# Layer-normed cross-attention plus a SiLU-gated feed-forward summed over experts

A Trainium2 kernel in raw Bass, and a series of changes to it. Each change is traced through the code, then its result is given.

The kernel normalizes the query rows, projects queries, keys and values, and runs 16-head cross-attention over 8 batches in 16 slots, each covering half of one batch's heads. It then normalizes the result again and runs a gated feed-forward, adding the down projections of all experts in PSUM. Operands are split into high and low parts so that matmuls in narrower formats keep precision. Each engine has its own queue with `Fori` loops for the repeated slots and experts. Counting semaphores order the engines' sharing of the eight PSUM banks and of the SBUF buffers that are reused.

## The inputs

The reference program's inputs, by name, type and shape:

~~~text
x: float32 [8, 256, 128]
ctx_512: float32 [8, 64, 64]
L0_xattn_Wq: float32 [128, 128]
L0_xattn_bq: float32 [128]
L0_xattn_Wk: float32 [64, 128]
L0_xattn_bk: float32 [128]
L0_xattn_Wv: float32 [64, 128]
L0_xattn_bv: float32 [128]
L0_xattn_Wo: float32 [128, 128]
L0_xattn_bo: float32 [128]
L0_ffn_Wg: float32 [8, 128, 512]
L0_ffn_Wu: float32 [8, 128, 512]
L0_ffn_Wd: float32 [8, 512, 128]
~~~

## The kernel

This version passes the check below. Parts that the changes do not touch are left out, as marked.

~~~python
from contextlib import ExitStack
import concourse.bass as bass
from concourse import mybir
from concourse.alu_op_type import AluOpType as ALU
F32 = mybir.dt.float32
BF16 = mybir.dt.bfloat16
F16 = mybir.dt.float16
I32 = mybir.dt.int32
F32R = mybir.dt.float32r
ACT = mybir.ActivationFunctionType
AX = mybir.AxisListType
P = 128
EPS = 1e-5
X_SCALE = 256.0
W_TOP = 2.0 ** 13
def build(nc, x, ctx_in, Wq, bq, Wk, bk, Wv, bv, Wo, bo, Wg, Wu, Wd, out):
    B, LQ, D = x.shape
    _, LK, DC = ctx_in.shape
    E, _, F = Wg.shape
    H = 16
    DH = D // H
    SCALE = float(DH) ** -0.5
    T = LQ // P
    NT = B * T
    R = 4
    J = H // R
    PAIRS = H // 2
    VC = 2 * DH + 2
    CB = 512 // LQ
    NC = B // CB
    CH = CB * LQ
    FT = F // P
    WE = FT * P
    KT_TILES = B * LK // P
    assert D == P and 2 * LK == P and FT == 4 and CH == 512 and NT == 16
    with ExitStack() as es:
        def sb(name, shape, dt=F32):
            return es.enter_context(nc.sbuf_tensor(name, shape, dt))
        def sem(name):
            return es.enter_context(nc.semaphore(name))
# ... lines 41 to 45 left out
        wo_sb = sb("wo_sb", [P, D])
        bq_sb = sb("bq_sb", [P, 1])
        bo_sb = sb("bo_sb", [P, D])
        w32 = sb("w32", [P, 3, E, WE])
        w16 = sb("w16", [P, 6, E, WE], F16)
        w_op = sb("w_op", [P, R, 3, 32])
        wk_op = sb("wk_op", [DC + 1, R, 3, 32])
        bq_op = sb("bq_op", [P, R])
        ident_op = sb("ident_op", [P, R, 3, 32])
        ident = sb("ident", [P, P])
        k_mask = sb("k_mask", [P, J])
# ... lines 57 to 66 left out
        xbo = x_sb
        x1 = x_sb
        xh = sb("xh", [P, NC, CH], F16)
        xl = sb("xl", [P, NC, CH], F16)
        ctxT = sb("ctxT", [DC + 1, B, 2, LK])
        q_hi = sb("q_hi", [P, B - CB, LQ], F32R)
        q_lo = sb("q_lo", [P, B - CB, LQ], F32R)
        q_all = w16[:, :, :, :].rearrange("p m e f -> p (m e f)").bitcast(F32R)[:, 0:R * (B - CB) * LQ].rearrange(
            "p (r b q) -> p r b q", r=R, b=B - CB)
        k_rows = sb("k_rows", [P, R, B, LK], F32R)
        v_res = sb("v_res", [P, B, PAIRS, DH])
        v_part = [sb(f"v_part{n}", [P, B, PAIRS, VC], BF16) for n in range(3)]
        q_op = sb("q_op", [P, 2, R, LQ], F32R)
        k_op = [sb(f"k_op{i}", [P, R, J * LK], F32R) for i in range(2)]
        nmax = [sb(f"nmax{i}", [P, 2, T, J]) for i in range(2)]
        nmax_parts = [sb(f"nmax_parts{i}", [P, 2, T, 32]) for i in range(2)]
        prob = [sb(f"prob{i}", [P, 4, LQ]) for i in range(2)]
        p_hi = [sb(f"p_hi{i}", [P, 4, LQ], F16) for i in range(2)]
        p_lo = [sb(f"p_lo{i}", [P, 4, LQ], F16) for i in range(2)]
        rsum = sb("rsum", [P, T, PAIRS, 2])
        o_sb = sb("o_sb", [P, T, H, DH])
        oT = sb("oT", [P, LQ])
        wmaxe = sb("wmaxe", [P, 3, E])
        wmax = sb("wmax", [P, 3])
        wmaxd = sb("wmaxd", [3, 4])
        wexp = sb("wexp", [P, 3])
        wscale = sb("wscale", [P, 3])
        fac = sb("fac", [P, 8])
        sg = [xnT[0][:, :], xnT[1][:, :]] + [sb(f"sg{i}", [P, CH])[:, :] for i in (2, 3)]
        h32 = [prob[i // 2][:, 2 * (i % 2):2 * (i % 2) + 2, :].rearrange("p r q -> p (r q)") for i in range(4)]
        hh = [p_hi[i // 2][:, 2 * (i % 2):2 * (i % 2) + 2, :].rearrange("p r q -> p (r q)") for i in range(4)]
        hl = [p_lo[i // 2][:, 2 * (i % 2):2 * (i % 2) + 2, :].rearrange("p r q -> p (r q)") for i in range(4)]
        yT = v_res[:, :, :, :].rearrange("p b r d -> p (b r d)")
        y_sb = [sb("y_sb", [P, CH])[:, :], xn[:, 4:8, :].rearrange("p t d -> p (t d)")]
        ps = es.enter_context(nc.psum_tensor("ps", [P, 8, 512], F32))
        s_table = sem("table_loaded")
        ST_BANK, O_BANK, OT_BANK = 4, 6, 7
        XT_BANK = (6, 4, 6, 4)
        Q_BANK = (4, 5, 7, 6, 5, 7, 5)
        X2_BANK = (1, 5, 5, 5)
        U = 2 * B
        s_x = [sem(f"x_loaded{c}") for c in range(NC)]
        s_bo, s_rep = sem("bo_loaded"), sem("weight_columns_repeated")
        s_wsc = sem("weights_scaled")
        s_wme = sem("expert_weight_max")
        s_qall = [sem(f"query_rows_loaded{c}") for c in range(1, NC)]
        s_ctx, s_wq, s_small = sem("ctx_loaded"), sem("wq_loaded"), sem("small_loaded")
        s_w = [sem(f"ffn_weights_loaded{n}") for n in range(E // 2)]
        s_ident, s_cst, s_pset, s_vset, s_mask = (sem("identity_set"), sem("constants_set"), sem("operands_cleared"), sem("ones_set"),
                                                  sem("mask_set"))
        s_bq_ps, s_bqr, s_wv, s_wo = sem("bq_in_psum"), sem("bq_loaded"), sem("wv_loaded"), sem("wo_loaded")
        s_ctxT_ps, s_ctxT, s_kT_ps, s_v_ps = sem("ctxT_in_psum"), sem("ctxT_copied"), sem("kT_in_psum"), sem("v_in_psum")
        s_kh, s_kl = sem("k_hi_ready"), sem("k_lo_ready")
        s_v1, s_vr, s_v2, s_v3 = sem("v_part1"), sem("v_residue"), sem("v_part2"), sem("v_part3")
        s_bqs = sem("query_scaled")
        s_st, s_mv, s_ve, s_rstd, s_xn = sem("ln1_stats"), sem("ln1_mean_var"), sem("ln1_var_eps"), sem("ln1_rstd"), sem("ln1_rows")
        s_xnT_ps, s_xnT, s_xbo = sem("xnT_in_psum"), sem("xnT_copied"), sem("x_plus_bo")
        s_q_ps, s_qh, s_ql = sem("q_in_psum"), sem("q_hi_ready"), sem("q_lo_ready")
        s_qop = [[sem(f"q_operand_loaded{i}_{h}") for h in range(2)] for i in range(2)]
        s_kop = sem("k_operand_ready")
        s_s_ps, s_nm, s_nmh, s_nml = sem("scores_in_psum"), sem("max_ready"), sem("max_hi"), sem("max_parts")
        s_nmT_ps, s_nmT = sem("maxT_in_psum"), sem("maxT_copied")
        s_st_ps, s_p, s_ph, s_pl = sem("shifted_in_psum"), sem("prob_ready"), sem("prob_hi"), sem("prob_lo")
        s_o_ps, s_rs, s_o = sem("out_in_psum"), sem("sums_inverted"), sem("out_normed")
        s_oT_ps, s_oT, s_wo_ps, s_x1 = sem("oT_in_psum"), sem("oT_copied"), sem("wo_in_psum"), sem("x1_ready")
        s_wmax, s_wmT_ps, s_wm1, s_wd = sem("weight_max"), sem("weight_maxT_in_psum"), sem("weight_max_all"), sem("weight_max_diag")
        s_wb_ps, s_fac = sem("weight_max_in_psum"), sem("factors")
        s_wh, s_wl = sem("weights_hi"), sem("weights_lo")
        s_st2, s_mv2, s_ve2, s_rstd2, s_xn2 = sem("ln2_stats"), sem("ln2_mean_var"), sem("ln2_var_eps"), sem("ln2_rstd"), sem("ln2_rows")
        s_x2_ps, s_xh, s_xl = sem("x2T_in_psum"), sem("x2T_hi"), sem("x2T_lo")
        s_g, s_u, s_sg, s_h, s_hh, s_hl, s_d = (sem("gate_in_psum"), sem("up_in_psum"), sem("silu_ready"), sem("h_ready"),
                                                sem("h_hi"), sem("h_lo"), sem("down_added"))
        s_yT, s_y_ps, s_y, s_out = sem("yT_ready"), sem("y_in_psum"), sem("y_ready"), [sem(f"rows_stored{i}") for i in range(2)]
# ... lines 140 to 147 left out
        def _(sp):
            def rows(c):
                sp.dma_start(x_by_b[:, CB * c:CB * c + CB], x_view[:, CB * c:CB * c + CB]).then_inc(s_x[c], 16)
            def weights(e):
                for m in range(3):
                    dst = w32[:, m, e:e + 2, :]
                    if m == 2:
                        dst = dst.rearrange("p e (t d) -> p e t d", t=FT)
                    sp.dma_start(dst, w_view[m][:, e:e + 2]).then_inc(s_w[e // 2], 16)
# ... lines 157 to 159 left out
            sp.dma_start(wk_sb[DC:DC + 1, :], bk.rearrange("(a d) -> a d", a=1)).then_inc(s_small, 16)
            sp.dma_start(bq_sb[:, :], bq.rearrange("(d a) -> d a", a=1)).then_inc(s_bqr, 16)
            sp.dma_start(wq_sb[:, :], Wq).then_inc(s_wq, 16)
            rows(1)
# ... lines 164 to 179 left out
            def query_operand(b, i, h):
                sp.wait_ge(s_st_ps, b * 2 + (h - 3))
                for to, rows in ((slice(0, 64), slice(0, 64)), (slice(64, 96), slice(0, 32))):
                    sp.dma_start(q_op[to, i, 2 * h:2 * h + 2, :].bitcast(F32),
                                 q_all[rows, 2 * h:2 * h + 2, bass.ds(b - CB, 1), :].rearrange("p r a q -> p r (a q)").bitcast(F32)
                                 ).then_inc(s_qop[i][h], 16)
            def chunk_operands(b):
                for i in range(2):
                    for h in range(2):
                        query_operand(b + i, i, h)
# ... lines 190 to 208 left out
        def _(pool):
# ... lines 210 to 220 left out
            def root(c):
                pool.wait_ge(s_ve, c + 1)
                pool.tensor_tensor(rstd[:, 4 * c:4 * c + 4], vare[:, 4 * c:4 * c + 4], half_c[:, :], ALU.pow).then_inc(s_rstd, 1)
            def add_bo(c):
                pool.wait_ge(s_xn, 4 * c + 4)
                pool.tensor_tensor(xbo[:, 4 * c:4 * c + 4, :], x_sb[:, 4 * c:4 * c + 4, :],
                                   bo_sb[:, :].unsqueeze(1).to_broadcast([P, 4, D]), ALU.add).then_inc(s_xbo, 1)
# ... lines 228 to 232 left out
            def prob_low(u, h, reuse):
                pool.wait_ge(s_ph, u + 1)
                if reuse:
                    pool.wait_ge(s_o_ps, u - 1)
                pool.tensor_tensor(p_lo[h][:, :, :], prob[h][:, :, :], p_hi[h][:, :, :], ALU.subtract).then_inc(s_pl, 1)
            def key_operand(u, b, i, h):
                pool.wait_ge(s_st_ps, u - 3)
                pool.tensor_tensor(k_op[i][:, 2 * h:2 * h + 2, :].rearrange("p r (j k) -> p r j k", j=J),
                                   k_rows[:, 2 * h:2 * h + 2, bass.ds(b, 1), :].bitcast(F32).to_broadcast([P, 2, J, LK]),
                                   k_mask[:, :].unsqueeze(1).unsqueeze(3).to_broadcast([P, 2, J, LK]), ALU.mult).then_inc(s_kop, 1)
            for u in range(4):
                prob_low(u, u % 2, u >= 2)
            pool.wait_ge(s_kop, 8)
            with pool.Fori(1, U // 4 - 1) as n:
                for v in range(4):
                    prob_low(n * 4 + v, v % 2, True)
                    key_operand(n * 4 + (v + 4), n * 2 + (v // 2 + 2), v // 2, v % 2)
            prob_low(U - 4, 0, True)
            def root2(c):
                pool.wait_ge(s_ve2, c + 1)
                pool.tensor_tensor(rstd[:, 4 * c:4 * c + 4], vare[:, 4 * c:4 * c + 4], half_c[:, :], ALU.pow).then_inc(s_rstd2, 1)
            def weights_low(e):
                for m in range(3):
                    pool.wait_ge(s_wh, e * 3 + (m + 1))
                    pool.tensor_tensor(w16[:, 3 + m, bass.ds(e, 1), :], w32[:, m, bass.ds(e, 1), :], w16[:, m, bass.ds(e, 1), :],
                                       ALU.subtract).then_inc(s_wl, 1)
            root2(0)
            for u in range(U - 3, U):
                prob_low(u, u % 2, True)
            weights_low(1)
            root2(1)
            with pool.Fori(2, E) as e:
                weights_low(e)
            for c in range(2, NC):
                root2(c)
        @block.scalar
        def _(act):
            act.wait_ge(s_cst, 2)
            nc.scalar.activation(silu_c[:, :], half_c[:, :], ACT.Exp).then_inc(s_table, 1)
            act.wait_ge(s_ctxT_ps, 1)
            for m in range(2):
                nc.scalar.copy(ctxT[0:DC, :, m, :], ps[0:DC, 7, :].rearrange("p (b k) -> p b k", k=LK)).then_inc(s_ctxT, 1)
            act.wait_ge(s_wq, 16)
            nc.scalar.mul(w_op[:, :, :, :], wq_sb[:, :].rearrange("p (r a d) -> p r a d", r=R, a=1).to_broadcast([P, R, 3, 32]), SCALE).then_inc(s_bqs, 1)
            act.wait_ge(s_bq_ps, 1)
            nc.scalar.mul(bq_op[0:3 * 32, :], ps[0:3 * 32, 4, 0:R], SCALE).then_inc(s_bqs, 1)
            def key_high(r):
                act.wait_ge(s_kT_ps, r + 1)
                if r == 0:
                    act.wait_ge(s_pset, 1)
                nc.scalar.copy(k_rows[0:3 * 32, r, :, :], ps[0:3 * 32, r, :].rearrange("p (b k) -> p b k", k=LK)).then_inc(s_kh, 1)
            def rows_T(c):
                act.wait_ge(s_xnT_ps, c + 1)
                nc.scalar.copy(xnT[c % 2][:, :], ps[:, XT_BANK[c], :]).then_inc(s_xnT, 1)
            def query_high(c):
                act.wait_ge(s_q_ps, R + c)
                nc.scalar.activation(q_hi[:, CB * (c - 1):CB * c, :], ps[:, Q_BANK[R + c - 1], :].rearrange("p (b q) -> p b q", q=LQ),
                                     ACT.Identity, bias=bqs[:, 0:1]).then_inc(s_qh, 1)
            def first_query_high(r):
                act.wait_ge(s_q_ps, r + 1)
                nc.scalar.activation(q_op[0:3 * 32, :, r, :], ps[0:3 * 32, Q_BANK[r], :].rearrange("p (b q) -> p b q", q=LQ),
                                     ACT.Identity, bias=bq_op[0:3 * 32, r:r + 1]).then_inc(s_qh, 1)
            key_high(0)
            key_high(1)
            rows_T(0)
            nc.scalar.mul(bqs[:, :], bq_sb[:, :], SCALE).then_inc(s_bqs, 1)
            act.wait_ge(s_bqs, 2)
            nc.scalar.mul(wq_sb[:, :], wq_sb[:, :], SCALE).then_inc(s_bqs, 1)
            key_high(2)
            key_high(3)
            act.wait_ge(s_bqs, 4)
            for r in range(R):
                first_query_high(r)
            rows_T(1)
            act.wait_ge(s_v_ps, 1)
            act.wait_ge(s_pset, 4)
            for n in range(2):
                for j in range(2):
                    half = slice(LK * j, LK * j + LK)
                    nc.scalar.copy(v_part[0][half, 4 * n:4 * n + 4, :, DH * j:DH * j + DH].rearrange("p b r d -> p (b r) d"),
                                   ps[half, 2 + n, :].rearrange("p (r j d) -> p r j d", j=2, d=DH)[:, :, j, :]).then_inc(s_v1, 1)
            query_high(1)
            rows_T(2)
            query_high(2)
            act.wait_ge(s_vr, 4)
            for j in range(2):
                half = slice(LK * j, LK * j + LK)
                nc.scalar.copy(v_part[1][half, :, :, DH * j:DH * j + DH].rearrange("p b r d -> p (b r) d"),
                               v_res[half, :, :, :].rearrange("p b r d -> p (b r) d")).then_inc(s_v2, 1)
            def shift_rows(u, i, h):
                act.wait_ge(s_nmT_ps, u + 1)
                nc.scalar.copy(q_op[3 * 32:P, i, 2 * h:2 * h + 2, :],
                               ps[0:32, 2 * h, :].rearrange("p (r q) -> p r q", r=2)).then_inc(s_nmT, 1)
            shift_rows(0, 0, 0)
            rows_T(3)
            query_high(3)
            def exps(u, h, reuse):
                act.wait_ge(s_st_ps, u + 1)
                if reuse:
                    act.wait_ge(s_pl, u - 1)
                nc.scalar.activation(prob[h][:, :, :], ps[:, ST_BANK:ST_BANK + 2, :].rearrange("p r (t q) -> p (r t) q", t=2),
                                     ACT.Exp).then_inc(s_p, 1)
            def high_part(u, h, reuse):
                act.wait_ge(s_p, u + 1)
                if reuse:
                    act.wait_ge(s_o_ps, u - 1)
                nc.scalar.copy(p_hi[h][:, :, :], prob[h][:, :, :]).then_inc(s_ph, 1)
            def out_T(b):
                act.wait_ge(s_oT_ps, b + 1)
                nc.scalar.copy(oT[:, :], ps[:, OT_BANK, 0:LQ]).then_inc(s_oT, 1)
            def slot(u, b, v, at):
                exps(u, v % 2, at >= 2)
                if at + 1 < U:
                    shift_rows(u + 1, (v + 1) // 2 % 2, (v + 1) % 2)
                if v % 2 == 0 and at >= 4:
                    out_T(b - 2)
                high_part(u, v % 2, at >= 2)
            def rows_high(c):
                act.wait_ge(s_x2_ps, c + 1)
                nc.scalar.activation(xh[:, c, :], ps[:, X2_BANK[c], :], ACT.Copy, scale=X_SCALE).then_inc(s_xh, 1)
# ... lines 353 to 365 left out
            def weights(e):
                for m in range(3):
                    weight_high(m, e)
            def weight_high(m, e):
                act.wait_ge(s_wsc, e * 3 + (m + 1))
                nc.scalar.copy(w16[:, m, bass.ds(e, 1), :], w32[:, m, bass.ds(e, 1), :]).then_inc(s_wh, 1)
            weights(0)
            def silu(i, u):
                act.wait_ge(s_g, i + 1)
                nc.scalar.activation(sg[u], ps[:, u % 2, :], ACT.Silu, scale=fac[:, 0:1]).then_inc(s_sg, 1)
            def high(i, u):
                act.wait_ge(s_h, i + 1)
                nc.scalar.copy(hh[u], h32[u]).then_inc(s_hh, 1)
            def body(e, fresh, split=False):
                for u in range(FT):
# ... lines 381 to 388 left out
                    if split and u < 3:
                        weight_high(u, e + 1)
            body(0, True, True)
            out_T(B - 1)
            rows_high(1)
            with act.Fori(1, E - 1) as e:
                body(e, False, True)
            body(E - 1, False)
            for c in range(1, NC):
# ... lines 398 to 405 left out
        def _(dve):
            nc.vector.memset(ctxT[DC:DC + 1, :, :, :], 1.0).then_inc(s_vset, 1)
            nc.vector.memset(ones3[:, :], 1.0).then_inc(s_vset, 1)
            dve.wait_ge(s_ident, 1)
            nc.vector.tensor_copy(ident_op[:, :, :, :], ident[:, :].rearrange("p (r a d) -> p r a d", r=R, a=1).to_broadcast([P, R, 3, 32])).then_inc(s_rep, 1)
            nc.vector.tensor_reduce(k_mask[0:3 * 32, :], ident[0:3 * 32, :].rearrange("p (a j d) -> p j a d", j=J, d=DH), AX.XY, ALU.add).then_inc(s_mask, 1)
            nc.vector.tensor_reduce(k_mask[3 * 32:P, :], ident[3 * 32:P, :].rearrange("p (n c) -> p c n", c=J), AX.X, ALU.add).then_inc(s_mask, 1)
# ... lines 413 to 421 left out
            def norm_rows(c):
                dve.wait_ge(s_rstd, c + 1)
                if c >= 2:
                    dve.wait_ge(s_xnT_ps, c - 1)
                for t in range(4 * c, 4 * c + 4):
                    nc.vector.tensor_scalar(xn[:, t % 8, :], x_sb[:, t, :], mv[:, t, 0:1], rstd[:, t:t + 1], ALU.subtract, ALU.mult).then_inc(s_xn, 1)
            def key_low(r):
                dve.wait_ge(s_kh, r + 1)
                nc.vector.tensor_tensor(k_rows[64:96, r, :, :], ps[64:96, r, :].rearrange("p (b k) -> p b k", k=LK),
                                        k_rows[64:96, r, :, :].bitcast(F32), ALU.subtract).then_inc(s_kl, 1)
            def first_query_low(r):
                dve.wait_ge(s_qh, r + 1)
                nc.vector.scalar_tensor_tensor(out=q_op[32:64, :, r, :], in0=ps[32:64, Q_BANK[r], :].rearrange("p (b q) -> p b q", q=LQ),
                                               scalar=bq_op[32:64, r:r + 1], in1=q_op[32:64, :, r, :].bitcast(F32),
                                               op0=ALU.add, op1=ALU.subtract).then_inc(s_ql, 1)
            def query_low(c):
                dve.wait_ge(s_qh, R + c)
                nc.vector.scalar_tensor_tensor(out=q_lo[:, CB * (c - 1):CB * c, :], in0=ps[:, Q_BANK[R + c - 1], :].rearrange("p (b q) -> p b q", q=LQ),
                                               scalar=bqs[:, 0:1], in1=q_hi[:, CB * (c - 1):CB * c, :].bitcast(F32),
                                               op0=ALU.add, op1=ALU.subtract).then_inc(s_ql, 1)
            def key_operand(u, b, i, h, reuse):
                if reuse:
                    dve.wait_ge(s_st_ps, u - 3)
                nc.vector.tensor_tensor(k_op[i][:, 2 * h:2 * h + 2, :].rearrange("p r (j k) -> p r j k", j=J),
                                        k_rows[:, 2 * h:2 * h + 2, bass.ds(b, 1), :].bitcast(F32).to_broadcast([P, 2, J, LK]),
                                        k_mask[:, :].unsqueeze(1).unsqueeze(3).to_broadcast([P, 2, J, LK]), ALU.mult).then_inc(s_kop, 1)
# ... lines 448 to 464 left out
            def row_max(u, h):
                dve.wait_ge(s_s_ps, u + 1)
                nc.vector.tensor_reduce(nmax[h][:, :, :, :], ps[:, 2 * h:2 * h + 2, :].rearrange("p r (t j k) -> p (r t j) k", t=T, j=J),
                                        AX.X, ALU.max, negate=True).then_inc(s_nm, 1)
                dve.wait_ge(s_nm, u + 1)
                hi, lo = nmax_parts[h][:, :, :, 0:J], nmax_parts[h][:, :, :, J:2 * J]
# ... lines 471 to 482 left out
            def residual(b):
                dve.wait_ge(s_wo_ps, b + 1)
                nc.vector.tensor_tensor(x1[:, bass.ds(b * T, T), :], ps[:, OT_BANK, LQ:2 * LQ].rearrange("p (t d) -> p t d", t=T),
                                        xbo[:, bass.ds(b * T, T), :], ALU.add).then_inc(s_x1, 1)
            def weight_scale(m, e):
                nc.vector.tensor_scalar(w32[:, m, bass.ds(e, 1), :], w32[:, m, bass.ds(e, 1), :], wscale[:, m:m + 1], None, ALU.mult).then_inc(s_wsc, 1)
            def weights_low0():
                for m in range(3):
                    dve.wait_ge(s_wh, m + 1)
                    nc.vector.tensor_tensor(w16[:, 3 + m, 0, :], w32[:, m, 0, :], w16[:, m, 0, :], ALU.subtract).then_inc(s_wl, 1)
            def norm2(c):
                dve.wait_ge(s_x1, CB * (c + 1))
                for t in range(4):
                    nc.vector.bn_stats(stats[:, t, :], x1[:, c * 4 + t, :]).then_inc(s_st2, 1)
                dve.wait_ge(s_st2, c * 4 + 4)
                for t in range(4):
                    nc.vector.bn_aggr(mv[:, t, :], stats[:, t, :]).then_inc(s_mv2, 1)
                dve.wait_ge(s_mv2, c * 4 + 4)
                nc.vector.tensor_scalar(vare[:, 4 * c:4 * c + 4], mv[:, 0:4, 1], EPS, None, ALU.add).then_inc(s_ve2, 1)
                if c > 0:
                    dve.wait_ge(s_x2_ps, c)
            def norm2_rows(c):
                dve.wait_ge(s_rstd2, c + 1)
                for t in range(4):
                    nc.vector.tensor_scalar(xn[:, t, :], x1[:, c * 4 + t, :], mv[:, t, 0:1], rstd[:, c * 4 + t:c * 4 + t + 1],
                                            ALU.subtract, ALU.mult).then_inc(s_xn2, 1)
            def rows_low(c):
                dve.wait_ge(s_xh, c + 1)
                nc.vector.scalar_tensor_tensor(out=xl[:, c, :], in0=ps[:, X2_BANK[c], :], scalar=X_SCALE,
                                               in1=xh[:, c, :], op0=ALU.mult, op1=ALU.subtract).then_inc(s_xl, 1)
            def weights_max(e):
                nc.vector.tensor_reduce(wmaxe[:, :, bass.ds(e, 1)], w32[:, :, bass.ds(e, 1), :], AX.X, ALU.max,
                                        apply_absolute_value=True).then_inc(s_wme, 1)
            def slot(u, b, v, at):
                if v % 2 == 1 and at >= 5:
                    residual(b - 2)
                if v % 2 == 1 and at >= 3:
                    norm_out(b - 1)
                if at + 2 < U:
                    row_max(u + 2, v % 2)
                if at < 4:
                    key_operand(u + 4, b + 2, v // 2, v % 2, True)
            norm_stats(0)
            dve.wait_ge(s_small, 32)
            nc.vector.tensor_copy(wk_op[:, :, :, :], wk_sb[:, :].rearrange("p (r a d) -> p r a d", r=R, a=1).to_broadcast([DC + 1, R, 3, 32])).then_inc(s_rep, 1)
            dve.wait_ge(s_pset, 4)
            for j in range(2):
# ... lines 530 to 533 left out
            key_low(1)
            norm_stats(2)
            key_low(2)
            norm_rows(1)
            key_low(3)
            dve.wait_ge(s_mask, 2)
            dve.wait_ge(s_kl, R)
            key_operand(0, 0, 0, 0, False)
            norm_stats(3)
            first_query_low(0)
            first_query_low(1)
            key_operand(1, 0, 0, 1, False)
            first_query_low(2)
            first_query_low(3)
            norm_rows(2)
            dve.wait_ge(s_pset, 6)
            row_max(0, 0)
            norm_rows(3)
            value_residue()
            query_low(1)
            row_max(1, 1)
            query_low(2)
            value_last()
            query_low(3)
            key_operand(2, 1, 1, 0, False)
            key_operand(3, 1, 1, 1, False)
            for n in range(E // 2):
                dve.wait_ge(s_w[n], 48)
            for u in range(4):
                slot(u, u // 2, u, u)
                if u % 2 == 1:
                    weights_max(u // 2)
            dve.wait_ge(s_xbo, NC)
            with dve.Fori(1, U // 4 - 1) as n:
                for v in range(4):
                    slot(n * 4 + v, n * 2 + v // 2, v, 4 + v)
                    if v % 2 == 0:
                        weights_max(n * 2 + v // 2)
            slot(U - 4, B - 2, 0, U - 4)
            norm2(0)
            weights_max(E - 2)
            slot(U - 3, B - 2, 1, U - 3)
            weights_max(E - 1)
            dve.wait_ge(s_wme, E)
            nc.vector.tensor_reduce(wmax[:, :], wmaxe[:, :, :], AX.X, ALU.max).then_inc(s_wmax, 1)
            norm2_rows(0)
            dve.wait_ge(s_wmT_ps, 1)
            nc.vector.tensor_reduce(wmaxd[:, 3:4], ps[0:3, 0, 0:P], AX.X, ALU.max).then_inc(s_wm1, 1)
            dve.wait_ge(s_wm1, 1)
            nc.vector.tensor_scalar(wmaxd[:, 0:3], ident[0:3, 0:3], wmaxd[:, 3:4], None, ALU.mult).then_inc(s_wd, 1)
            dve.wait_ge(s_wb_ps, 1)
            nc.vector.tensor_scalar(wmax[:, :], ps[:, 0, LQ:LQ + 3], 1e-30, 1e30, ALU.max, ALU.min).then_inc(s_wm1, 1)
            dve.wait_ge(s_wm1, 2)
            nc.vector.tensor_scalar(wexp[:, :].bitcast(I32), wmax[:, :].bitcast(I32), 0x7F800000, None, ALU.bitwise_and).then_inc(s_wm1, 1)
            dve.wait_ge(s_wm1, 3)
            nc.vector.reciprocal(fac[:, 4:7], wexp[:, :]).then_inc(s_wm1, 1)
            dve.wait_ge(s_wm1, 4)
            nc.vector.tensor_scalar(wscale[:, :], fac[:, 4:7], W_TOP, None, ALU.mult).then_inc(s_wm1, 1)
            nc.vector.tensor_scalar(fac[:, 0:1], wexp[:, 0:1], 1.0 / (W_TOP * X_SCALE), None, ALU.mult).then_inc(s_wm1, 1)
            nc.vector.tensor_scalar(fac[:, 1:2], fac[:, 4:5], 0.5 / (W_TOP * X_SCALE), None, ALU.mult).then_inc(s_wm1, 1)
            nc.vector.tensor_scalar(fac[:, 3:4], wexp[:, 0:1], wexp[:, 1:2], 2.0 / W_TOP, ALU.mult, ALU.mult).then_inc(s_wm1, 1)
            dve.wait_ge(s_wm1, 8)
            nc.vector.tensor_scalar(fac[:, 2:3], fac[:, 3:4], wexp[:, 2:3], None, ALU.mult).then_inc(s_fac, 1)
            dve.wait_ge(s_fac, 1)
            for m in range(3):
                weight_scale(m, 0)
            slot(U - 1, B - 1, 3, U - 1)
            rows_low(0)
            weights_low0()
            residual(B - 2)
            norm_out(B - 1)
            def hidden(i, u):
                dve.wait_ge(s_u, i + 1)
                dve.wait_ge(s_sg, i + 1)
                nc.vector.scalar_tensor_tensor(out=h32[u], in0=ps[:, 2 + u % 2, :], scalar=fac[:, 1:2],
                                               in1=sg[u], op0=ALU.mult, op1=ALU.mult).then_inc(s_h, 1)
            def low(i, u):
                dve.wait_ge(s_hh, i + 1)
                nc.vector.tensor_tensor(hl[u], h32[u], hh[u], ALU.subtract).then_inc(s_hl, 1)
            def y_out(c):
                dve.wait_ge(s_d, (c + 1) * (E * FT))
                if c > 0:
                    dve.wait_ge(s_y_ps, c)
                nc.vector.tensor_scalar(yT, ps[:, 4, :], fac[:, 2:3], None, ALU.mult).then_inc(s_yT, 1)
# ... lines 618 to 623 left out
            def body(e, fresh=False, c=None, split=False):
# ... lines 625 to 630 left out
                        low(i - 1, (u - 1) % 4)
                    if c is not None:
                        if u == 1 and c > 0:
                            y_out(c - 1)
                        if u == 1 and c + 1 < NC:
                            norm2(c + 1)
                        if u == 2 and c + 1 < NC:
                            norm2_rows(c + 1)
                if c is not None:
                    if c > 0:
                        y_add(c - 1)
                    if c + 1 < NC:
                        rows_low(c + 1)
            body(0, True, 0, True)
            residual(B - 1)
            with dve.Fori(1, E - 1) as e:
                body(e, split=True)
            body(E - 1)
            for c in range(1, NC):
                body(E * c, False, c)
                with dve.Fori(E * c + 1, E * c + E) as e:
                    body(e)
            low(NC * E * FT - 1, 3)
            y_out(NC - 1)
            y_add(NC - 1)
        @block.tensor
        def _(pe):
            pe.wait_ge(s_ident, 1)
            def warm(count):
                for _ in range(count):
                    nc.tensor.transpose(ps[:, 5, 0:P], ident[:, :], ident[:, :])
            warm(12)
            pe.wait_ge(s_ctx, 16)
            for n in range(KT_TILES):
                mm = nc.tensor.transpose(ps[0:DC, 7, P * n:P * n + P], ctx_sb[:, n, :], ident[:, :])
            mm.then_inc(s_ctxT_ps, 1)
            pe.wait_ge(s_rep, 2)
            pe.wait_ge(s_bqr, 16)
            for r in range(R):
                mm = nc.tensor.matmul(ps[0:3 * 32, 4, r:r + 1], ident_op[:, r, :, :].rearrange("p a d -> p (a d)"), bq_sb[:, :], start=True, stop=True)
            mm.then_inc(s_bq_ps, 1)
            warm(10)
            def keys(r):
                nc.tensor.matmul(ps[0:3 * 32, r, :], wk_op[:, r, :, :].rearrange("p a d -> p (a d)"), ctxT[:, :, 0, :], start=True, stop=True).then_inc(s_kT_ps, 1)
            def rows_T(c):
                pe.wait_ge(s_xn, 4 * c + 4)
                for t in range(4):
                    mm = nc.tensor.transpose(ps[:, XT_BANK[c], P * t:P * t + P], xn[:, (4 * c + t) % 8, :], ident[:, :])
                mm.then_inc(s_xnT_ps, 1)
            def first_queries(r):
                nc.tensor.matmul(ps[0:3 * 32, Q_BANK[r], :], w_op[:, r, :, :].rearrange("p a d -> p (a d)"), xnT[0][:, :], start=True, stop=True).then_inc(s_q_ps, 1)
            def queries(c):
                pe.wait_ge(s_xnT, c + 1)
                nc.tensor.matmul(ps[:, Q_BANK[R + c - 1], :], wq_sb[:, :], xnT[c % 2][:, :], start=True, stop=True).then_inc(s_q_ps, 1)
            def scores(u, i, h, reuse):
                pe.wait_ge(s_kop, u + 1)
                if reuse:
                    pe.wait_ge(s_nmT, u - 1)
                for t in range(T):
                    for r in range(2):
                        mm = nc.tensor.matmul(ps[:, 2 * h + r, J * LK * t:J * LK * (t + 1)], q_op[0:3 * 32, i, 2 * h + r, P * t:P * t + P],
                                              k_op[i][0:3 * 32, 2 * h + r, :], start=True, stop=True)
                mm.then_inc(s_s_ps, 1)
            def maxima_T(u, h):
                pe.wait_ge(s_nml, u + 1)
                for r in range(2):
                    for t in range(T):
                        mm = nc.tensor.transpose(ps[0:32, 2 * h, LQ * r + P * t:LQ * r + P * t + P], nmax_parts[h][:, r, t, :], ident[:, :])
                mm.then_inc(s_nmT_ps, 1)
            def shifted(u, i, h, reuse):
                pe.wait_ge(s_nmT, u + 1)
                if reuse:
                    pe.wait_ge(s_p, u)
                for r in range(2):
                    for t in range(2):
                        mm = nc.tensor.matmul(ps[:, ST_BANK + r, LQ * t:LQ * t + LQ], k_op[i][:, 2 * h + r, P * t:P * t + P],
                                              q_op[:, i, 2 * h + r, :], start=True, stop=True)
                mm.then_inc(s_st_ps, 1)
            def values(u, b, h, reuse):
                pe.wait_ge(s_ph, u + 1)
                pe.wait_ge(s_pl, u + 1)
                if reuse and h == 0:
                    pe.wait_ge(s_o, b * T)
                for t in range(T):
                    for r in range(4):
                        c0 = (t * PAIRS + 4 * h + r) * VC
                        terms = [(p_hi, 0), (p_hi, 1), (p_hi, 2), (p_lo, 0), (p_lo, 1), (p_lo, 2)]
                        for k, (part, n) in enumerate(terms):
                            mm = nc.tensor.matmul(ps[:, O_BANK, c0:c0 + VC], part[h][:, r, P * t:P * t + P],
                                                  v_part[n][:, bass.ds(b, 1), 4 * h + r, :].rearrange("p a c -> p (a c)"),
                                                  start=(k == 0), stop=(k == len(terms) - 1))
                mm.then_inc(s_o_ps, 1)
            def out_T(b):
                pe.wait_ge(s_o, b * T + T)
                for t in range(T):
                    mm = nc.tensor.transpose(ps[:, OT_BANK, P * t:P * t + P], o_sb[:, t, :, :].rearrange("p h d -> p (h d)"), ident[:, :])
                mm.then_inc(s_oT_ps, 1)
            def project(b):
                pe.wait_ge(s_oT, b + 1)
                for t in range(T):
                    mm = nc.tensor.matmul(ps[:, OT_BANK, LQ + D * t:LQ + D * t + D], oT[:, P * t:P * t + P], wo_sb[:, :], start=True, stop=True)
                mm.then_inc(s_wo_ps, 1)
            def rows2_T(c):
                pe.wait_ge(s_xn2, c * 4 + 4)
                for t in range(4):
                    mm = nc.tensor.transpose(ps[:, X2_BANK[c], P * t:P * t + P], xn[:, t, :], ident[:, :])
                mm.then_inc(s_x2_ps, 1)
            def slot(u, b, v, at, n):
                i, h = v // 2, v % 2
                if at + 2 < U:
                    if at >= 2:
                        pe.wait_ge(s_qop[1 - i][h], n * 32 + 32 * i)
                    scores(u + 2, 1 - i, h, True)
                if at + 1 < U:
                    shifted(u + 1, (v + 1) // 2 % 2, (v + 1) % 2, True)
                if h == 0 and at >= 4:
                    project(b - 2)
                if at >= 1:
                    values(u - 1, b - 1 + h, 1 - h, h == 1 and at >= 3)
                if at + 2 < U:
                    maxima_T(u + 2, h)
                if h == 1 and at >= 3:
                    out_T(b - 1)
            pe.wait_ge(s_ctxT, 2)
            pe.wait_ge(s_vset, 1)
            keys(0)
            keys(1)
            rows_T(0)
            keys(2)
            keys(3)
            pe.wait_ge(s_xnT, 1)
            pe.wait_ge(s_bqs, 2)
            for r in range(R):
                first_queries(r)
            pe.wait_ge(s_ql, 1)
            rows_T(1)
            pe.wait_ge(s_ql, 2)
            pe.wait_ge(s_bqs, 4)
            queries(1)
            scores(0, 0, 0, False)
            pe.wait_ge(s_kl, R)
            pe.wait_ge(s_wv, 32)
            for b in range(B):
                mm = nc.tensor.matmul(ps[:, 2 + b // 4, P * (b % 4):P * (b % 4) + P], ctxT[:, b, :, :].rearrange("p m k -> p (m k)"),
                                      wv_sb[:, :], start=True, stop=True)
            mm.then_inc(s_v_ps, 1)
            pe.wait_ge(s_ql, R)
            rows_T(2)
            queries(2)
            pe.wait_ge(s_vr, 4)
            scores(1, 0, 1, False)
            maxima_T(0, 0)
            rows_T(3)
            pe.wait_ge(s_ql, R + 1)
            queries(3)
            pe.wait_ge(s_ql, R + NC - 1)
            shifted(0, 0, 0, False)
            maxima_T(1, 1)
            pe.wait_ge(s_v3, 2)
            pe.wait_ge(s_wo, 16)
            for u in range(4):
                slot(u, u // 2, u, u, 0)
            with pe.Fori(1, U // 4 - 1) as n:
# ... lines 794 to 797 left out
            pe.wait_ge(s_wmax, 1)
            nc.tensor.transpose(ps[0:3, 0, 0:P], wmax[:, :], ident[:, :]).then_inc(s_wmT_ps, 1)
            rows2_T(0)
            slot(U - 2, B - 1, 2, U - 2, U // 4 - 1)
            pe.wait_ge(s_wd, 1)
            nc.tensor.matmul(ps[:, 0, LQ:LQ + 3], ones3[0:3, :], wmaxd[0:3, 0:3], start=True, stop=True).then_inc(s_wb_ps, 1)
            slot(U - 1, B - 1, 3, U - 1, U // 4 - 1)
            project(B - 2)
            values(U - 1, B - 1, 1, False)
            def three(dst, m, e, cols, hi, lo, start, stop):
                ws_hi = w16[:, m, bass.ds(e, 1), cols].rearrange("p a c -> p (a c)")
                ws_lo = w16[:, 3 + m, bass.ds(e, 1), cols].rearrange("p a c -> p (a c)")
                nc.tensor.matmul(dst, ws_hi, hi, start=start, stop=False)
                nc.tensor.matmul(dst, ws_hi, lo, start=False, stop=False)
                return nc.tensor.matmul(dst, ws_lo, hi, start=False, stop=stop)
            def gate_up(i, c, e, u, fresh, arriving):
                if arriving:
# ... lines 815 to 817 left out
                cols = slice(P * u, P * u + P)
                three(ps[:, u % 2, :], 0, e, cols, xh[:, c, :], xl[:, c, :], True, True).then_inc(s_g, 1)
                if arriving:
                    pe.wait_ge(s_wl, e * 3 + 2)
                if not fresh:
                    pe.wait_ge(s_h, i - 1)
                three(ps[:, 2 + u % 2, :], 1, e, cols, xh[:, c, :], xl[:, c, :], True, True).then_inc(s_u, 1)
            def down(i, e, u, start, stop):
                pe.wait_ge(s_hl, i + 1)
                three(ps[:, 4, :], 2, e, slice(P * u, P * u + P), hh[u], hl[u], start, stop).then_inc(s_d, 1)
# ... lines 828 to 841 left out
            def rows_back(c):
# ... lines 843 to 845 left out
                for t in range(4):
                    mm = nc.tensor.transpose(ps[:, 6, P * t:P * t + P], yT[:, P * t:P * t + P], ident[:, :])
                mm.then_inc(s_y_ps, 1)
            pe.wait_ge(s_xl, 1)
            for c in range(NC):
                if c > 0:
                    pe.wait_ge(s_xl, c + 1)
                body(c, 0, first=True, arriving=(c == 0))
                if c == 0:
                    out_T(B - 1)
# ... lines 856 to 863 left out
            down(last - 2, E - 1, 2, False, False)
            down(last - 1, E - 1, 3, False, True)
            rows_back(NC - 1)
_INS = ["x", "ctx_512", "L0_xattn_Wq", "L0_xattn_bq", "L0_xattn_Wk", "L0_xattn_bk", "L0_xattn_Wv", "L0_xattn_bv",
        "L0_xattn_Wo", "L0_xattn_bo", "L0_ffn_Wg", "L0_ffn_Wu", "L0_ffn_Wd"]
def kernel(**inputs):
# ... lines 870 to 874 left out
    for name in _INS:
        a = np.ascontiguousarray(inputs[name])
        arrays[f"in_{name}"] = a
        args.append(nc.dram_tensor(f"in_{name}", a.shape, mybir.dt.from_np(a.dtype), kind="ExternalInput").ap())
    out = nc.dram_tensor("out_rows", inputs["x"].shape, F32, kind="ExternalOutput").ap()
# ... lines 880 to 883 left out
~~~

## The check

Each version is built for the chip and then run in the instruction-level simulator with its race detector on. The run must end, and the outputs must be finite and agree with the reference within bounds. A version can fail by a data race (a PSUM bank conflict among them), a semaphore race, a deadlock, NaN or inf, wrong values, a read of memory that it has not written, or a refusal by the build. The simulator fills memory that was never written with NaN and refuses most reads of bytes that still belong to an earlier tile.

## Change 1, to the kernel above

~~~diff
--- before.py
+++ after.py
@@ -274,8 +274,6 @@
                 nc.scalar.copy(ctxT[0:DC, :, m, :], ps[0:DC, 7, :].rearrange("p (b k) -> p b k", k=LK)).then_inc(s_ctxT, 1)
             act.wait_ge(s_wq, 16)
             nc.scalar.mul(w_op[:, :, :, :], wq_sb[:, :].rearrange("p (r a d) -> p r a d", r=R, a=1).to_broadcast([P, R, 3, 32]), SCALE).then_inc(s_bqs, 1)
-            act.wait_ge(s_bq_ps, 1)
-            nc.scalar.mul(bq_op[0:3 * 32, :], ps[0:3 * 32, 4, 0:R], SCALE).then_inc(s_bqs, 1)
             def key_high(r):
                 act.wait_ge(s_kT_ps, r + 1)
                 if r == 0:
@@ -293,6 +291,8 @@
                 nc.scalar.activation(q_op[0:3 * 32, :, r, :], ps[0:3 * 32, Q_BANK[r], :].rearrange("p (b q) -> p b q", q=LQ),
                                      ACT.Identity, bias=bq_op[0:3 * 32, r:r + 1]).then_inc(s_qh, 1)
             key_high(0)
+            act.wait_ge(s_bq_ps, 1)
+            nc.scalar.mul(bq_op[0:3 * 32, :], ps[0:3 * 32, 4, 0:R], SCALE).then_inc(s_bqs, 1)
             key_high(1)
             rows_T(0)
             nc.scalar.mul(bqs[:, :], bq_sb[:, :], SCALE).then_inc(s_bqs, 1)
@@ -567,13 +567,10 @@
             with dve.Fori(1, U // 4 - 1) as n:
                 for v in range(4):
                     slot(n * 4 + v, n * 2 + v // 2, v, 4 + v)
-                    if v % 2 == 0:
-                        weights_max(n * 2 + v // 2)
+                    weights_max(n * 4 + (v - 4))
             slot(U - 4, B - 2, 0, U - 4)
             norm2(0)
-            weights_max(E - 2)
             slot(U - 3, B - 2, 1, U - 3)
-            weights_max(E - 1)
             dve.wait_ge(s_wme, E)
             nc.vector.tensor_reduce(wmax[:, :], wmaxe[:, :, :], AX.X, ALU.max).then_inc(s_wmax, 1)
             norm2_rows(0)
@@ -664,12 +661,12 @@
             for n in range(KT_TILES):
                 mm = nc.tensor.transpose(ps[0:DC, 7, P * n:P * n + P], ctx_sb[:, n, :], ident[:, :])
             mm.then_inc(s_ctxT_ps, 1)
-            pe.wait_ge(s_rep, 2)
-            pe.wait_ge(s_bqr, 16)
-            for r in range(R):
-                mm = nc.tensor.matmul(ps[0:3 * 32, 4, r:r + 1], ident_op[:, r, :, :].rearrange("p a d -> p (a d)"), bq_sb[:, :], start=True, stop=True)
-            mm.then_inc(s_bq_ps, 1)
-            warm(10)
+            warm(7)
+            def bias_rows():
+                pe.wait_ge(s_bqr, 16)
+                for r in range(R):
+                    mm = nc.tensor.matmul(ps[0:3 * 32, 4, r:r + 1], ident_op[:, r, :, :].rearrange("p a d -> p (a d)"), bq_sb[:, :], start=True, stop=True)
+                mm.then_inc(s_bq_ps, 1)
             def keys(r):
                 nc.tensor.matmul(ps[0:3 * 32, r, :], wk_op[:, r, :, :].rearrange("p a d -> p (a d)"), ctxT[:, :, 0, :], start=True, stop=True).then_inc(s_kT_ps, 1)
             def rows_T(c):
@@ -753,7 +750,9 @@
                     out_T(b - 1)
             pe.wait_ge(s_ctxT, 2)
             pe.wait_ge(s_vset, 1)
+            pe.wait_ge(s_rep, 2)
             keys(0)
+            bias_rows()
             keys(1)
             rows_T(0)
             keys(2)
~~~

The change moves the `bq_op` bias matmuls and scaling behind the first key projection, shortens a `warm` run, and makes the slot loop call `weights_max` on every pass with a new index. Two things are to be checked: whether `s_bq_ps` and `s_bqs` still order every use of bank 4 and `bq_op`, and whether `wait_ge(s_wme, E)` covers every `wmaxe` column the final reduction reads.

On the tensor queue `keys(0)` now stands behind `pe.wait_ge(s_rep, 2)`, which covers `wk_op` and `ident_op`. `bias_rows()` follows: it waits only for `s_bqr`, writes columns 0 to 3 of bank 4 and raises `s_bq_ps`. Scalar runs `key_high(0)`, whose only tensor input is `keys(0)`, then waits for `s_bq_ps` and fills `bq_op`. That is its second `s_bqs` increment, after `w_op`. `first_queries(0)`, the next writer of bank 4, stands behind `pe.wait_ge(s_bqs, 2)`. `first_query_high` reads `bq_op` behind `act.wait_ge(s_bqs, 4)`, and `first_query_low` behind `s_qh`.

Slots 1 and 3 call `weights_max` for columns 0 and 1. The loop's `n` of 1 and 2 gives 0 to 3 and 4 to 7, every column for `E` = 8. These are ten increments, so `s_wme` at 8 counts only through column 5. Behind column 7, however, stands `row_max(14, 0)` of `slot(U - 4, B - 2, 0, U - 4)`, and `dve.wait_ge(s_nm, u + 1)` holds the queue for its reduce. The Trainium skill's page "VectorE: DVE Perf Modes" states that a semaphore removes a stale same-engine read, and this wait, for a vector instruction behind column 7, stands before the reduction, so `wmax` is reduced from eight finished columns.

Verdict: it passes the check.

Result: the version passed the check.

## Change 2, to the kernel above

~~~diff
--- before.py
+++ after.py
@@ -567,13 +567,10 @@
             with dve.Fori(1, U // 4 - 1) as n:
                 for v in range(4):
                     slot(n * 4 + v, n * 2 + v // 2, v, 4 + v)
-                    if v % 2 == 0:
-                        weights_max(n * 2 + v // 2)
+                    weights_max(n * 4 + (v - 4))
             slot(U - 4, B - 2, 0, U - 4)
             norm2(0)
-            weights_max(E - 2)
             slot(U - 3, B - 2, 1, U - 3)
-            weights_max(E - 1)
             dve.wait_ge(s_wme, E)
             nc.vector.tensor_reduce(wmax[:, :], wmaxe[:, :, :], AX.X, ALU.max).then_inc(s_wmax, 1)
             norm2_rows(0)
~~~

The change calls `weights_max` on every pass of the vector engine's slot loop with index `n * 4 + (v - 4)` and drops the two calls after the loop. Two things are to be checked: whether the indices, with those of the first four slots, reach all `E` columns of `wmaxe`, and whether `s_wme` at `E` means every column is complete before the reduction into `wmax`.

With `LQ` = 256 there are 8 batches, `U` is 16 and the loop runs for `n` = 1 and 2. `n * 4 + (v - 4)` gives 0 to 3 and then 4 to 7, which are all columns for `E` = 8. Slots 1 and 3 have already written columns 0 and 1. `row_max(6, 0)`, with its wait on `s_nm`, stands between those writes and the second ones, and `w32` is the same for both because `weight_scale` comes after `s_fac`.

The calls add ten to `s_wme`, and `dve.wait_ge(s_wme, E)` asks for 8, which the call for column 5 supplies. Columns 6 and 7 are covered by other lines. Behind column 7 the queue holds `row_max(14, 0)` with `dve.wait_ge(s_nm, u + 1)` at 15, then `norm2(0)` with waits for 4 on `s_st2` and `s_mv2`. The Trainium skill's page "VectorE: DVE Perf Modes" states that a semaphore or one intervening vector operation removes a stale same-engine read. Both lie before the reduction, so it reads eight complete columns.

Verdict: it passes the check.

Result: the version passed the check.

## Change 3, to the kernel above

~~~diff
--- before.py
+++ after.py
@@ -669,7 +669,6 @@
             for r in range(R):
                 mm = nc.tensor.matmul(ps[0:3 * 32, 4, r:r + 1], ident_op[:, r, :, :].rearrange("p a d -> p (a d)"), bq_sb[:, :], start=True, stop=True)
             mm.then_inc(s_bq_ps, 1)
-            warm(10)
             def keys(r):
                 nc.tensor.matmul(ps[0:3 * 32, r, :], wk_op[:, r, :, :].rearrange("p a d -> p (a d)"), ctxT[:, :, 0, :], start=True, stop=True).then_inc(s_kT_ps, 1)
             def rows_T(c):
@@ -739,7 +738,7 @@
                 i, h = v // 2, v % 2
                 if at + 2 < U:
                     if at >= 2:
-                        pe.wait_ge(s_qop[1 - i][h], n * 32 + 32 * i)
+                        pe.wait_ge(s_qop[1 - i][h], n * 16 + 16 * i)
                     scores(u + 2, 1 - i, h, True)
                 if at + 1 < U:
                     shifted(u + 1, (v + 1) // 2 % 2, (v + 1) % 2, True)
~~~

The change removes the `warm(10)` transposes after the bias matmuls and halves the value the tensor engine's `slot` waits for on `s_qop`. Two things are to be checked: whether no later access to `ps` bank 5 or other instruction depends on the removed transposes for its order, and whether the `s_qop` threshold guarantees that both transfers of `query_operand` have landed before `scores` reads `q_op`.

`warm(10)` writes columns 0 to 127 of bank 5 and carries no `then_inc`, so no wait counts it. The next user of that bank is `first_queries(1)`, since `Q_BANK[1]` is 5; it is on the same tensor queue with `start=True`, and its readers follow through `s_q_ps`. Nothing is ordered by the removed transposes.

`query_operand` issues two transfers, each ending in `.then_inc(s_qop[i][h], 16)`: one fills partitions 0 to 63 of `q_op`, the other 64 to 95. One call adds 32, and no wait separates the two. In slot 2, `n` is 0, `i` is 1 and `h` is 0, so `n * 16 + 16 * i` makes the wait on `s_qop[0][0]` ask for 16. `scores(4, 0, 0, True)` then reads partitions 0 to 95.

The Trainium skill's page "DMA: Bandwidth & Descriptors" says that transfers in flight on one semaphore can fill each other's count. Either transfer can meet 16, so the matmuls can read rows still holding batch 0's queries. The threshold also falls further behind as `n` grows, but slot 2's wait is first in the queue.

Verdict: it fails with a semaphore race.

Result: the version failed with a semaphore race.

~~~text
SemaphoreRace: PE (I-1892) waits for semaphore $150 q_operand_loaded0_0 >= 16, which can be met by SP (I-99) (incremented it to 16) and also by SP (I-100) (incremented it to 32): on hardware the wait may pass after either.
~~~

## Change 4, on top of change 1

~~~diff
--- before.py
+++ after.py
@@ -567,10 +567,13 @@
             with dve.Fori(1, U // 4 - 1) as n:
                 for v in range(4):
                     slot(n * 4 + v, n * 2 + v // 2, v, 4 + v)
-                    weights_max(n * 4 + (v - 4))
+                    if v % 2 == 0:
+                        weights_max(n * 2 + v // 2)
             slot(U - 4, B - 2, 0, U - 4)
             norm2(0)
+            weights_max(E - 2)
             slot(U - 3, B - 2, 1, U - 3)
+            weights_max(E - 1)
             dve.wait_ge(s_wme, E)
             nc.vector.tensor_reduce(wmax[:, :], wmaxe[:, :, :], AX.X, ALU.max).then_inc(s_wmax, 1)
             norm2_rows(0)
~~~

The change puts `weights_max` back on every second pass of the slot loop with index `n * 2 + v // 2`, and restores the calls for `E - 2` and `E - 1` after it. Two things are to be checked: whether all calls together write each `wmaxe` column and bring `s_wme` to `E` only after the last, and whether each reads `w32` before `weight_scale` rewrites it.

Slots 1 and 3 call `weights_max(u // 2)` for columns 0 and 1. The loop runs for `n` = 1 and 2, and only `v` = 0 and 2 call it, so `n * 2 + v // 2` gives 2, 3, 4 and 5. With `E` = 8 the two calls behind the loop take 6 and 7. That is eight calls on eight different columns with one `s_wme` increment each. The count is 8 only once all of them, `weights_max(E - 1)` included, have completed, and `dve.wait_ge(s_wme, E)` stands directly before the reduction into `wmax`.

The calls read `w32`, whose four pairs of experts are awaited by `dve.wait_ge(s_w[n], 48)` before slot 0; three transfers of 16 make each 48. `weight_scale` rewrites `w32` in place, and its first call stands behind `dve.wait_ge(s_fac, 1)`. `s_fac` comes from `wexp`, which comes from the maximum that the tensor engine transposes behind `s_wmax`, and `s_wmax` is raised by that same reduction. Every read of `w32` by `weights_max` is therefore complete before the first rewrite.

Verdict: it passes the check.

Result: the version passed the check.
